# A change to a kernel

A Trainium2 kernel in raw Bass. Each change is traced through the code before it is run; then its result is given, and at the end why.

## The kernel

This version passes the check below. Parts that the changes do not touch are left out, as marked.

~~~python
from contextlib import ExitStack
import concourse.bass as bass
from concourse import mybir
F32 = mybir.dt.float32
F32R = mybir.dt.float32r
BF16 = mybir.dt.bfloat16
I32 = mybir.dt.int32
ALU = mybir.AluOpType
ACT = mybir.ActivationFunctionType
AX_X = mybir.AxisListType.X
P = 128
RING = 3
HEADS, DH, RANK = 16, 16, 32
# ... lines 14 to 16 left out
IN, SCORES, PROBS, CROSS, FFN = range(5)
LAST_SKEW = FFN
# ... lines 19 to 21 left out
class Batch:
    def __init__(self, at, skew):
        self.n = at - skew
        self.slot = self.n % RING
        self.turn = self.n // RING
    def chunks_done(self, order, c):
# ... lines 28 to 37 stand in the diff
    es = ExitStack()
    with es:
        def sb(name, shape, dt=F32):
            return es.enter_context(nc.sbuf_tensor(name, shape, dt))
        def ps(name, shape, dt=F32):
            return es.enter_context(nc.psum_tensor(name, shape, dt))
        def sem(name):
            return es.enter_context(nc.semaphore(name))
        ident = sb("ident", [P, P])
        identb = sb("identb", [P, P], BF16)
        mask_s = sb("mask_s", [P, 4, P], BF16)
        mask_t = sb("mask_t", [P, 4, P], BF16)
        ones_row = sb("ones_row", [1, P])
        neg_half = sb("neg_half", [P, NT])
# ... lines 52 to 65 stand in the diff
        bq_fold = sb("bq_fold", [P, KC])
        c1 = sb("c1", [P, C])
# ... lines 68 to 74 stand in the diff
        row_max = sb("row_max", [P, NT, 2, HEADS // 2])
        shift_parts = sb("shift_parts", [HEADS, 2, T], F32R)
        shift = shift_parts[:, 1, :].bitcast(F32)
        v_pad = [sb(f"v_pad{r}", [P, NT, HEADS, VW]) for r in range(RING)]
        p = [sb(f"p{c}", [P, 1024]) for c in range(6)]
        yu = sb("yu", [P, HEADS // 4, T])
        yu_flat = yu[:].rearrange("p a b -> p (a b)")
# ... lines 82 to 96 stand in the diff
        sum1 = sb("sum1", [P, NT, C])
        sum2 = sb("sum2", [P, NT, C])
        rows = sum2[0:1, :, :]
        sum3 = sb("sum3", [P, NT, C])
        bn = [sb(f"bn{i}", [P, NT, 6]) for i in range(3)]
# ... lines 102 to 108 left out
        x1T = sb("x1T", [P, KC, T])
# ... lines 110 to 117 left out
        x2T = sb("x2T", [P, KC, 1 + T])
# ... lines 119 to 121 left out
        k_act = [sb("k_act_" + part, [P, KC, T], F32R) for part in ("hi", "lo")]
        r_tanh = sb("r_tanh", [P, NT, C])
# ... lines 124 to 126 left out
        k_act_f32 = x1T
        x3 = sum3
        parts_dram = [[nc.dram_tensor(f"parts_dram{s}_{r}", [KC * P, 2, T], F32, kind="Internal").ap()
                       for r in range(RING)] for s in range(2)]
        ps_s = ps("ps_s", [P, 1024])
        ps_t = ps("ps_t", [P, 1024])
        ps_o = ps("ps_o", [P, NT, 512])
        ps_m = [ps(f"ps_m{i}", [P, 512]) for i in range(2)]
# ... lines 135 to 148 stand in the diff
        yu_ready = [sem(f"yu_ready{c}") for c in range(2)]
        v_ = sems("xT_lo", "yT_lo", "q_lo", "k_lo", "o_inverse", "y_ready", "shift_done", "shift_hi", "shift_lo",
                  "s2_max_done", "s2_neg_done", "s2_rec_done", "a_ready", "sum1_done", "sum2_done", "sum3_done",
                  "gated_done", "xr_ready", "xk_ready", "xk_lo", "k_act_lo")
        bn_done = [sem(f"bn_done{i}") for i in range(3)]
        mv_done = [sem(f"mv_done{i}") for i in range(3)]
        g_ = sems("x_c_ready", "x1p_ready", "dx_done", "xr_lo")
        var_done = [sem(f"var_done{i}") for i in range(3)]
        rstd_done = [sem(f"rstd_done{i}") for i in range(3)]
        neg_mean_done = [sem(f"neg_mean_done{i}") for i in range(3)]
        offset_done = [sem(f"offset_done{i}") for i in range(3)]
        x_loaded = sem("x_loaded")
        parts_saved = [[sem(f"parts_saved{s}_{r}") for r in range(RING)] for s in range(2)]
        stack_loaded = [sem(f"stack_loaded{r}") for r in range(RING)]
        shift_loaded = [sem(f"shift_loaded{r}") for r in range(RING)]
        ctx_loaded = sem("ctx_loaded")
# ... lines 165 to 172 stand in the diff
        consts_ready = sem("consts_ready")
        consts_step = sem("consts_step")
        dve_consts = sem("dve_consts")
        ident_ready = sem("ident_ready")
# ... lines 177 to 194 stand in the diff
            return ps_m[WHERE[what][0]]
        def bank_free(pe, what, at):
            bank, i = WHERE[what]
            users = BANK_USERS[bank]
            for back in range(1, 3 * len(users)):
                j = (i - back) % len(users)
                _, skew, read = users[j]
                at_j = at + (i - back - j) // len(users)
                if live(at_j, skew):
                    pe.wait_ge(read, Batch(at_j, skew).n + 1)
                    break
            return ps_m[bank]
# ... lines 207 to 218 left out
        def flat(t):
            return t[:].rearrange("p a b -> p (a b)")
        def live(at, skew):
            return 0 <= Batch(at, skew).n < B
        def run_steps(step, ahead=0, between=None):
            for t in range(B + LAST_SKEW + ahead):
                step(t)
                if t == 0 and between:
# ... lines 227 to 245 stand in the diff
            for i, v in enumerate((bo, proj_b)):
                sp.dma_start(rows[:, i, :], v.rearrange("(o c) -> o c", o=1)).then_inc(small_loaded, 16)
            sp.dma_start(mask_i[:], mask_in.rearrange("(m o) -> m o", o=1)).then_inc(small_loaded, 16)
# ... lines 249 to 256 stand in the diff
                at = at - 1
                b = Batch(at, IN)
                if live(at, PROBS):
                    c = Batch(at, PROBS)
                    wait(sp, v_["sum1_done"], c.n)
                    sp.dma_start(x_res[:], tokens(x, c.n).rearrange("(j p) c -> p j c", p=P)).then_inc(x_res_loaded, 16)
                if live(at, IN):
                    if b.n == 0:
                        sp.wait_ge(consts_ready, 1)
                    if b.n >= RING:
                        before_it = Batch(at - 3, IN)
                        sp.wait_ge(t_filled, before_it.chunks_done(T_ORDER, T_ORDER[-1]))
                    for s, ready, which in ((0, "q_lo", (0, 0, 1)), (1, "k_lo", (0, 1, 0))):
                        sp.wait_ge(v_[ready], b.n + 1)
                        sp.dma_start(parts_dram[s][b.slot].rearrange("(a p) w t -> p a w t", p=P), parts[s][:].bitcast(F32)) \
                            .then_inc(parts_saved[s][b.slot], 16)
                        sp.wait_ge(parts_saved[s][b.slot], b.dma_count(1))
                        for g in range(2):
                            for row, part in enumerate(which):
                                src = parts_dram[s][b.slot].rearrange("(j g d) w t -> g w d j t", g=2, d=DH)[g, part]
                                r0 = 64 * g + DH * row
                                sp.dma_start(stack[s][b.slot][r0:r0 + DH].bitcast(F32), src) \
# ... lines 279 to 286 stand in the diff
                    for g in range(2):
                        for part in range(2):
                            r0 = 64 * g + ONES_ROW + part
                            sp.dma_start(stack[0][c.slot][r0:r0 + 1].bitcast(F32),
                                         shift_parts[8 * g:8 * g + 8, part, :].bitcast(F32)).then_inc(shift_loaded[c.slot], 16)
                if live(at, FFN):
                    c = Batch(at, FFN)
                    for j in range(NT):
                        sp.wait_ge(x3_ready[j], c.n + 1)
                        sp.dma_start(tokens(out, c.n)[j * P:(j + 1) * P, :], x3[:, j, :]).then_inc(out_saved, 16)
            run_steps(step, ahead=1)
            sp.wait_ge(out_saved, 16 * NT * B)
        @block.tensor
        def _(pe):
            bank_no = [0]
# ... lines 302 to 337 stand in the diff
                                            raw["Wq"][:, a, k * P:(k + 1) * P], lsr_prod[:, a, :], start=True, stop=True)
            last.then_inc(setup_filled, 1)
            bank = setup_bank()
            for a in range(KC):
# ... lines 342 to 352 stand in the diff
                        last = nc.tensor.matmul(bank[:, k * C:(k + 1) * C], raw["Wxk"][:, a, k * P:(k + 1) * P],
                                                raw["Wxq"][:, a, :], start=(a == 0), stop=(a == KC - 1))
                last.then_inc(setup_filled, 1)
# ... lines 356 to 362 stand in the diff
                                         start=(a == 0 and e == 0), stop=False)
                nc.tensor.matmul(bank[:, 0:C], ones_row[:], rows[:, 0, :], start=False, stop=True).then_inc(setup_filled, 1)
                bank = setup_bank()
                nc.tensor.matmul(bank[:, 0:C], ones_row[:], rows[:, 1, :], start=True, stop=True).then_inc(setup_filled, 1)
                assert bank_no[0] == SETUP_TOTAL
                pe.wait_ge(setup_taken, SETUP_TOTAL)
            def turn_tiles(bank, src):
                for k in range(KC):
                    for j in range(NT):
                        last = nc.tensor.transpose(bank[:, k * T + j * P:k * T + (j + 1) * P],
                                                   src[:, j, k * P:(k + 1) * P], ident[:])
                return last
            def rows_out(bank, w, src):
                n = src.shape[-1]
                for a in range(KC):
                    for k in range(KC):
                        last = nc.tensor.matmul(bank[:, a * n:(a + 1) * n], w[:, k, a * P:(a + 1) * P], src[:, k, :],
                                                start=(k == 0), stop=(k == KC - 1))
                return last
            def tokens_out(bank, src, w, tiles=NT, rows=P):
                for j in range(tiles):
                    for k in range(KC):
                        last = nc.tensor.matmul(bank[0:rows, j * C:(j + 1) * C], src[:, k, j * P:j * P + rows], w[:, k, :],
                                                start=(k == 0), stop=(k == KC - 1))
                return last
# ... lines 388 to 403 left out
            def scores(b, c, target, free, free_count, done, left, right, mask):
                wait(pe, free, free_count)
# ... lines 406 to 427 left out
                last.then_inc(done, 1)
            def step(at):
                A, Sb, Pb, X, F = (Batch(at, s) for s in range(5))
                on = [live(at, s) for s in range(5)]
                def S(c):
                    if on[SCORES]:
                        if c == S_ORDER[0]:
                            pe.wait_ge(stack_loaded[Sb.slot], Sb.dma_count(12))
                        prev, count = before(S_ORDER, c, Sb)
                        scores(Sb, c, ps_s, max_done[prev], count, s_filled, stack[0], stack[1], mask_s)
                def Tr(c):
                    if on[PROBS]:
                        if c == T_ORDER[0]:
                            pe.wait_ge(shift_loaded[Pb.slot], Pb.dma_count(4))
                        prev, count = before(T_ORDER, c, Pb)
                        scores(Pb, c, ps_t, exp_done[prev], count, t_filled, stack[1], stack[0], mask_t)
                def PV(half):
# ... lines 445 to 447 left out
                    wait(pe, v_["y_ready"], b.n)
# ... lines 449 to 452 left out
                    for g in (2 * half, 2 * half + 1):
                        at_g = T * (g % 2)
                        for tile in range(NT):
                            for j in range(4):
                                h = 4 * g + j
                                c = 2 + g if tile == 0 else half
                                width = T - tile * P
                                at_h = column(c, h)
                                last = nc.tensor.matmul(ps_o[VW * j:VW * (j + 1), half, at_g + T - width:at_g + T],
                                                        v_pad[b.slot][:, tile, h, :], p[c][:, at_h:at_h + width],
# ... lines 463 to 472 stand in the diff
                    for i in range(NT):
                        for g in range(HEADS // 4):
                            last = nc.tensor.transpose(ps_o[:, i, g * P:(g + 1) * P], yu[:, g, i * P:(i + 1) * P], ident[:])
                    last.then_inc(filled["f_yu"], 1)
                S(0)
                Tr(0)
                if on[CROSS]:
                    bank = bank_free(pe, "yT", at)
                    pe.wait_ge(v_["y_ready"], X.n + 1)
                    turn_tiles(bank, y[:].rearrange("p j h d -> p j (h d)")).then_inc(filled["f_yT"], 1)
                S(2)
                if on[IN]:
                    bank = bank_free(pe, "q", at)
                    pe.wait_ge(v_["xT_lo"], A.n + 1)
                    rows_out_split(bank, "Wq", xT[A.slot]).then_inc(filled["f_q"], 1)
                Tr(2)
                if on[CROSS]:
                    bank = bank_free(pe, "z1", at)
                    pe.wait_ge(v_["yT_lo"], X.n + 1)
                    tokens_out_split(bank, yT, "Wo").then_inc(filled["f_z1"], 1)
                S(3)
                Tr(3)
                if on[FFN]:
                    bank = bank_free(pe, "x2T", at)
                    pe.wait_ge(a_["x2_ready"], F.n + 1)
                    turn_tiles(bank, x2).then_inc(filled["f_x2T"], 1)
                if on[IN]:
                    bank = bank_free(pe, "k", at)
                    rows_out_split(bank, "Wk", xT[A.slot]).then_inc(filled["f_k"], 1)
                S(1)
                Tr(1)
                if on[CROSS]:
                    bank = bank_free(pe, "x1T", at)
                    pe.wait_ge(a_["x1_ready"], X.n + 1)
                    turn_tiles(bank, x1).then_inc(filled["f_x1T"], 1)
                if on[SCORES]:
                    bank = bank_free(pe, "v", at)
                    pe.wait_ge(v_["xT_lo"], Sb.n + 1)
                    tokens_out_split(bank, xT[Sb.slot], "Wv").then_inc(filled["f_v"], 1)
                S(4)
                Tr(4)
                if on[CROSS]:
                    bank = bank_free(pe, "s2", at)
                    pe.wait_ge(a_["x1T_ready"], X.n + 1)
                    pe.wait_ge(a_["kxT_ready"], X.n + 1)
# ... lines 518 to 522 left out
                if on[FFN]:
                    bank = bank_free(pe, "k3", at)
                    pe.wait_ge(v_["xk_lo"], F.n + 1)
                    rows_out_split(bank, "Wkf", xk).then_inc(filled["f_k3"], 1)
                S(5)
                Tr(5)
                if on[FFN]:
                    bank = bank_free(pe, "r3", at)
                    pe.wait_ge(g_["xr_lo"], F.n + 1)
                    tokens_out_split(bank, xr, "Wr").then_inc(filled["f_r3"], 1)
                if on[CROSS]:
                    bank = bank_free(pe, "g", at)
                    pe.wait_ge(v_["a_ready"], X.n + 1)
                    for k in range(KC):
                        last = nc.tensor.matmul(bank[0:M, 0:C], a_nrm[:, k, :], wT["Wp"][:, k, :],
                                                start=(k == 0), stop=(k == KC - 1))
                    last.then_inc(filled["f_g"], 1)
                if on[SCORES]:
                    bank = bank_free(pe, "mT", at)
                    pe.wait_ge(max_done[5], Sb.n + 1)
                    for i in range(NT):
                        last = nc.tensor.transpose(bank[0:HEADS, i * P:(i + 1) * P],
# ... lines 545 to 557 stand in the diff
                    tokens_out_split(bank, k_act, "Wvf").then_inc(filled["f_v3"], 1)
                if on[CROSS]:
                    bank = bank_free(pe, "z2", at)
                    pe.wait_ge(a_["g_ready"], X.n + 1)
                    pe.wait_ge(a_["vx_ready"], X.n + 1)
                    for j in range(NT):
                        last = nc.tensor.matmul(bank[:, j * C:(j + 1) * C], vx[X.slot][:, j * P:(j + 1) * P], g_sb[:],
                                                start=True, stop=True)
                    last.then_inc(filled["f_z2"], 1)
# ... lines 567 to 577 stand in the diff
            def step(at):
                A, Sb, Pb, X, F = (Batch(at, s) for s in range(5))
                on = [live(at, s) for s in range(5)]
                def exp(c):
                    if not on[PROBS]:
                        return
                    act.wait_ge(t_filled, Pb.chunks_done(T_ORDER, c))
                    half = c if c in NARROW else (c - 2) // 2
                    wait(act, o_filled[half], Pb.n)
                    nc.scalar.activation(p[c][:], ps_t[:], ACT.Exp).then_inc(exp_done[c], 1)
                def split_hi(b, s, name, bias, what):
                    act.wait_ge(filled["f_" + what], b.n + 1)
                    prev = Batch(at - 1, IN)
                    if prev.n >= 0:
                        act.wait_ge(parts_saved[s][prev.slot], prev.dma_count(1))
# ... lines 593 to 597 left out
                def normalise(i, b, dst, src, done):
                    act.wait_ge(offset_done[i], b.n + 1)
                    for j in range(NT):
                        last = nc.scalar.activation(dst[:, j, :], src[:, j, :], ACT.Identity, bias=offset[i][:, j:j + 1],
                                                    scale=rstd[i][:, j:j + 1])
                    last.then_inc(a_[done], 1)
                def take_out(half):
                    if on[PROBS]:
                        act.wait_ge(o_filled[half], Pb.n + 1)
                        wait(act, filled["f_yu"], Pb.n)
# ... lines 608 to 616 stand in the diff
                    act.wait_ge(filled["f_yT"], X.n + 1)
                    wait(act, filled["f_z1"], X.n)
                    nc.scalar.copy(flat(yT[0]), bank_of("yT")[:]).then_inc(a_["yT_hi"], 1)
                if live(at - 1, CROSS):
                    wait(act, v_["sum3_done"], X1.n)
                    normalise(1, X1, x2, sum2, "x2_ready")
                if on[IN]:
                    split_hi(A, 0, "q_hi", [bq_fold[:, a:a + 1] for a in range(KC)], "q")
                exp(2)
                if live(at - 1, FFN):
# ... lines 627 to 630 left out
                if on[FFN]:
                    act.wait_ge(filled["f_x2T"], F.n + 1)
                    wait(act, v_["xr_ready"], F.n)
                    nc.scalar.copy(x2T[:, :, 1:1 + T], bank_of("x2T")[:].rearrange("p (a b) -> p a b", a=KC)) \
                        .then_inc(a_["x2T_ready"], 1)
# ... lines 636 to 638 left out
                if on[CROSS]:
                    wait(act, filled["f_x1T"], X.n)
                    normalise(0, X, x1, sum1, "x1_ready")
                exp(1)
                if on[FFN]:
                    act.wait_ge(v_["xk_ready"], F.n + 1)
                    wait(act, filled["f_k3"], F.n)
                    nc.scalar.copy(xk[0][:], xk_f32).then_inc(a_["xk_hi"], 1)
                if on[CROSS]:
                    act.wait_ge(filled["f_x1T"], X.n + 1)
                    wait(act, filled["f_s2"], X.n)
                    wait(act, v_["k_act_lo"], F.n)
                    nc.scalar.copy(flat(x1T), bank_of("x1T")[:]).then_inc(a_["x1T_ready"], 1)
                if on[SCORES]:
                    act.wait_ge(filled["f_v"], Sb.n + 1)
                    wait(act, o_filled[1], Sb.n - 2)
# ... lines 655 to 658 left out
                if on[FFN]:
                    act.wait_ge(v_["xr_ready"], F.n + 1)
                    wait(act, filled["f_r3"], F.n)
                    nc.scalar.copy(flat(xr[0]), flat(xr_f32)).then_inc(a_["xr_hi"], 1)
                exp(4)
                if on[CROSS]:
                    act.wait_ge(v_["s2_neg_done"], X.n + 1)
                    wait(act, v_["a_ready"], X.n)
# ... lines 667 to 670 left out
                if on[FFN]:
                    act.wait_ge(filled["f_k3"], F.n + 1)
                    wait(act, filled["f_v3"], F.n)
                    nc.scalar.activation(flat(k_act_f32), bank_of("k3")[:], ACT.Relu).then_inc(a_["k_relu_done"], 1)
# ... lines 675 to 679 left out
                if on[FFN]:
                    act.wait_ge(filled["f_r3"], F.n + 1)
                    wait(act, v_["sum3_done"], F.n)
                    nc.scalar.activation(flat(r_tanh), bank_of("r3")[:], ACT.Tanh, scale=0.5) \
                        .then_inc(a_["r_tanh_done"], 1)
                if on[FFN]:
                    act.wait_ge(a_["k_act_ready"], F.n + 1)
                    wait(act, filled["f_v3"], F.n)
                    nc.scalar.copy(flat(k_act[0]), flat(k_act_f32)).then_inc(a_["k_act_hi"], 1)
                if on[CROSS]:
                    act.wait_ge(filled["f_g"], X.n + 1)
                    wait(act, filled["f_z2"], X.n)
# ... lines 692 to 701 stand in the diff
                    wait(act, filled["f_s2"], Pb.n - 2)
                    nc.scalar.copy(flat(kxT[Pb.slot]), bank_of("kx")[:, 0:KC * M]).then_inc(a_["kxT_ready"], 1)
                if on[PROBS]:
                    act.wait_ge(filled["f_vx"], Pb.n + 1)
                    wait(act, filled["f_z2"], Pb.n - 2)
                    nc.scalar.copy(vx[Pb.slot][:], bank_of("vx")[0:M, 0:C]).then_inc(a_["vx_ready"], 1)
            act.wait_ge(setup_taken, SETUP_FIRST)
            run_steps(step, ahead=1)
        @block.vector
        def _(dve):
            taken, splits = [0], [0]
            def setup_take():
# ... lines 714 to 727 stand in the diff
            for r in range(RING):
                nc.vector.memset(v_pad[r][:, :, :, DH:VW], 0.0).then_inc(v_zeroed, 1)
# ... lines 730 to 765 stand in the diff
                on = [live(at, s) for s in range(5)]
                def row_maxima(c):
                    if not on[SCORES]:
                        return
                    dve.wait_ge(s_filled, Sb.chunks_done(S_ORDER, c))
                    if c == S_ORDER[0]:
                        wait(dve, filled["f_mT"], Sb.n)
# ... lines 773 to 786 left out
                def stats(i, b, src, summed):
                    dve.wait_ge(summed, b.n + 1)
                    wait(dve, mv_done[i], b.n)
# ... lines 790 to 793 left out
                    wait(dve, offset_done[i], b.n)
# ... lines 795 to 798 left out
                def attention_out():
# ... lines 800 to 803 left out
                    wait(dve, filled["f_yT"], X.n)
# ... lines 805 to 808 left out
                def mix(dst, mu, ready):
                    for k in range(KC):
                        last = nc.vector.scalar_tensor_tensor(dst[:, k, :], dx[:, k, :], cols[:, mu, k:k + 1],
                                                              x2T[:, k, 0:T], op0=ALU.mult, op1=ALU.add)
                    last.then_inc(v_[ready], 1)
                def low_of(value, t, hi, lo):
                    dve.wait_ge(a_[hi], F.n + 1)
                    nc.vector.tensor_tensor(t[1][:], value[:], t[0][:].bitcast(F32), ALU.subtract).then_inc(v_[lo], 1)
                def turned_lo(b, what, dst, used):
                    dve.wait_ge(a_[what + "_hi"], b.n + 1)
                    wait(dve, *used)
# ... lines 820 to 826 stand in the diff
                if live(at - 1, FFN):
                    stats(2, Batch(at - 1, FFN), sum3, v_["sum3_done"])
                if on[CROSS]:
                    turned_lo(X, "yT", yT, (filled["f_z1"], X.n))
                row_maxima(2)
                if on[IN]:
                    split_lo(A, 0, "q_hi", "q_lo", [bq_fold[:, a:a + 1] for a in range(KC)], "q")
                if on[CROSS]:
                    dve.wait_ge(filled["f_z1"], X.n + 1)
                    dve.wait_ge(g_["x_c_ready"], X.n + 1)
                    wait(dve, a_["x1_ready"], X.n)
                    nc.vector.tensor_tensor(flat(sum1), bank_of("z1")[:], flat(x_res), ALU.add) \
                        .then_inc(v_["sum1_done"], 1)
# ... lines 840 to 852 left out
                if on[CROSS]:
                    dve.wait_ge(filled["f_s2"], X.n + 1)
                    wait(dve, v_["s2_neg_done"], X.n)
                    nc.vector.tensor_reduce(s2_max[:], bank_of("s2")[:, 0:NT * M].rearrange("p (j m) -> p j m", j=NT),
                                            AX_X, ALU.max).then_inc(v_["s2_max_done"], 1)
                    dve.wait_ge(v_["s2_max_done"], X.n + 1)
                    wait(dve, a_["a_exp_done"], X.n)
                    nc.vector.tensor_scalar(s2_neg[:], s2_max[:], -XSCALE, None, ALU.mult) \
                        .then_inc(v_["s2_neg_done"], 1)
                if on[CROSS]:
                    dve.wait_ge(a_["a_exp_done"], X.n + 1)
                    wait(dve, v_["a_ready"], X.n)
                    nc.vector.reciprocal(s2_rec[:], s2_sum[:]).then_inc(v_["s2_rec_done"], 1)
                    dve.wait_ge(v_["s2_rec_done"], X.n + 1)
                    wait(dve, filled["f_g"], X.n)
# ... lines 868 to 871 left out
                if on[SCORES]:
                    dve.wait_ge(filled["f_mT"], Sb.n + 1)
                    prev = Batch(at - 1, SCORES)
                    if prev.n >= 0:
                        dve.wait_ge(shift_loaded[prev.slot], prev.dma_count(4))
                    nc.vector.tensor_scalar(shift, bank_of("mT")[0:HEADS, 0:T], -1.0, None, ALU.mult) \
                        .then_inc(v_["shift_done"], 1)
                if on[FFN]:
                    low_of(k_act_f32, k_act, "k_act_hi", "k_act_lo")
                if on[SCORES]:
                    dve.wait_ge(v_["shift_done"], Sb.n + 1)
                    nc.vector.tensor_copy(shift_parts[:, 0, :], shift).then_inc(v_["shift_hi"], 1)
                    dve.wait_ge(v_["shift_hi"], Sb.n + 1)
                    nc.vector.tensor_tensor(shift_parts[:, 1, :], shift, shift_parts[:, 0, :].bitcast(F32),
                                            ALU.subtract).then_inc(v_["shift_lo"], 1)
                if on[FFN]:
                    dve.wait_ge(filled["f_v3"], F.n + 1)
                    dve.wait_ge(a_["r_tanh_done"], F.n + 1)
                    nc.vector.scalar_tensor_tensor(flat(gated), flat(r_tanh), 1.0, bank_of("v3")[:],
                                                   op0=ALU.add, op1=ALU.mult).then_inc(v_["gated_done"], 1)
                if on[CROSS]:
                    dve.wait_ge(filled["f_z2"], X.n + 1)
                    dve.wait_ge(g_["x1p_ready"], X.n + 1)
                    wait(dve, a_["x2_ready"], X.n)
                    nc.vector.tensor_tensor(flat(sum2), bank_of("z2")[:], flat(x1p), ALU.add) \
                        .then_inc(v_["sum2_done"], 1)
                if on[FFN]:
                    dve.wait_ge(v_["gated_done"], F.n + 1)
                    wait(dve, out_saved, F.n * (16 * NT))
# ... lines 901 to 906 left out
        def _(pool):
            done = [0]
            def link(ins):
                done[0] += 1
                ins.then_inc(consts_step, 1)
                pool.wait_ge(consts_step, done[0])
            g = nc.gpsimd
            link(g.memset(ident[:], 0.0))
            g.affine_select(out=ident[:], in_=ident[:], compare_op=ALU.not_equal, fill=1.0, base=0,
                            pattern=[[-1, P]], channel_multiplier=1).then_inc(ident_ready, 1)
            pool.wait_ge(ident_ready, 1)
# ... lines 918 to 935 left out
            g.memset(x2T[:, :, 0:1], 0.0).then_inc(consts_ready, 1)
            pool.wait_ge(setup_taken, SETUP_TOTAL)
            def inverse_deviation(i, b):
                pool.wait_ge(mv_done[i], b.n + 1)
                wait(pool, (a_["x1_ready"], a_["x2_ready"], x3_ready[1])[i], b.n)
# ... lines 941 to 947 left out
            def step(at):
                A, Sb, Pb, X, F = (Batch(at, s) for s in range(5))
# ... lines 950 to 958 left out
                if on[FFN]:
                    pool.wait_ge(a_["x2T_ready"], F.n + 1)
                    wait(pool, v_["xr_ready"], F.n)
                    g.tensor_tensor(dx[:], x2T[:, :, 1:1 + T], x2T[:, :, 0:T], ALU.subtract) \
                        .then_inc(g_["dx_done"], 1)
                if on[FFN]:
                    pool.wait_ge(a_["xr_hi"], F.n + 1)
                    g.tensor_tensor(xr[1][:], xr_f32[:], xr[0][:].bitcast(F32), ALU.subtract) \
                        .then_inc(g_["xr_lo"], 1)
                if on[CROSS]:
                    pool.wait_ge(a_["x1_ready"], X.n + 1)
                    pool.wait_ge(filled["f_x1T"], X.n + 1)
                    g.tensor_tensor(x1p[:], x1[:], pb_rep[:].unsqueeze(1).to_broadcast([P, NT, C]), ALU.add) \
                        .then_inc(g_["x1p_ready"], 1)
# ... lines 973 to 983 stand in the diff
    from concourse import mybir as _mybir
# ... lines 985 to 992 stand in the diff
    args.append(nc.dram_tensor("out_x", shape, _mybir.dt.float32, kind="ExternalOutput").ap())
    decoder_layer(nc, *args)
    r = run_bass_kernel_spmd(nc, [arrays], core_ids=[0])
    return r.results[0]["out_x"]
~~~

## The check

Each version is built for the chip and then run in the instruction-level simulator with its race detector on. The run must end, and the outputs must be finite and agree with the reference within bounds. A version can fail by a data race, a semaphore race, a deadlock, NaN or inf, wrong values, a read of memory that it has not written, or a refusal by the build. The simulator fills memory that was never written with NaN and refuses most reads of bytes that still belong to an earlier tile.

## Change 1, to the kernel above

~~~diff
--- before.py
+++ after.py
@@ -28,10 +28,10 @@
         return len(order) * self.n + order.index(c) + 1
     def dma_count(self, dmas):
         return (self.turn + 1) * (16 * dmas)
-def decoder_layer(nc, x, ctx_in, mask_in, Wq, bq, Wk, bk, Wv, bv, Wo, bo, Wq_lsr, Wk_lsr,
-                  qkv_w, proj_w, proj_b, W_r, W_k, W_v, mu_r, mu_k, out):
+def decoder_layer(nc, x, x_turned, ctx_turned, mask_in, Wq, bq, WkT, bk, WvT, bv, WoT, bo, Wq_lsr_turned, Wk_lsr_turned,
+                  Wxq, Wxk, WxvT, WpT, proj_b, WrT, WkfT, WvfT, mu_r, mu_k, out):
     B, T, C = x.shape
-    M = ctx_in.shape[1]
+    M = ctx_turned.shape[2]
     NT, KC = T // P, C // P
     XSCALE = float(C // XATTN_HEADS) ** -0.5
     assert NT == 2 and KC == 2 and M <= P and C == HEADS * DH
@@ -52,14 +52,13 @@
         eps = sb("eps", [P, NT])
         minus_one = sb("minus_one", [P, NT])
         pause = sb("pause", [P, 1])
-        raw_names = ["Wk", "Wq", "Wv", "Wo", "Wxv", "Wp", "Wr", "Wkf", "Wvf", "Wxq", "Wxk"]
-        raw_dram = {"Wq": Wq, "Wk": Wk, "Wv": Wv, "Wo": Wo, "Wxq": qkv_w[0:C, :], "Wxk": qkv_w[C:2 * C, :],
-                    "Wxv": qkv_w[2 * C:3 * C, :], "Wp": proj_w, "Wr": W_r, "Wkf": W_k, "Wvf": W_v}
-        turned_names = ["Wk", "Wv", "Wo", "Wxv", "Wp", "Wr", "Wkf", "Wvf"]
-        SPLIT = ("Wq", "Wk", "Wv", "Wo", "Wr", "Wkf", "Wvf")
-        wT = {n: sb("T_" + n, [P, KC, C]) for n in turned_names if n not in SPLIT}
-        w_hi = {n: sb("hi_" + n, [P, KC, C], F32R) for n in SPLIT}
-        w_lo = {n: sb("lo_" + n, [P, KC, C], F32R) for n in SPLIT}
+        raw_names = ["Wq", "Wk", "Wv", "Wo", "Wr", "Wkf", "Wvf", "Wxq", "Wxk"]
+        weight_dram = {"Wq": Wq, "Wk": WkT, "Wv": WvT, "Wo": WoT, "Wxq": Wxq, "Wxk": Wxk, "Wxv": WxvT, "Wp": WpT,
+                       "Wr": WrT, "Wkf": WkfT, "Wvf": WvfT}
+        SPLIT = ("Wk", "Wv", "Wo", "Wr", "Wkf", "Wvf")
+        wT = {n: sb("T_" + n, [P, KC, C]) for n in ("Wxv", "Wp")}
+        w_hi = {n: sb("hi_" + n, [P, KC, C], F32R) for n in ("Wq",) + SPLIT}
+        w_lo = {n: sb("lo_" + n, [P, KC, C], F32R) for n in ("Wq",) + SPLIT}
         wx_fold = sb("wx_fold", [P, KC, C])
         cols = sb("cols", [P, 5, KC])
         BQ, BK, BV, MUR, MUK = range(5)
@@ -68,7 +67,7 @@
         pb_rep = sb("pb_rep", [P, C])
         mask_i = sb("mask_i", [M, 1], I32)
         keep = sb("keep", [M, 1])
-        x_in = sb("x_in", [P, NT, C])
+        x_in = sb("x_in", [P, KC, T])
         xT = [[sb(f"xT_{part}{r}", [P, KC, T], F32R) for part in ("hi", "lo")] for r in range(RING)]
         parts = [sb(f"parts{s}", [P, KC, 2, T], F32R) for s in range(2)]
         stack = [[sb(f"stack{s}_{r}", [P, HEADS // 2, T], F32R) for r in range(RING)] for s in range(2)]
@@ -82,15 +81,13 @@
         lsrT = yu_flat[0:RANK, 0:512].rearrange("r (s a p) -> r s a p", s=2, a=KC)
         lsr_prod = yu_flat[:, 512:768].rearrange("p (a b) -> p a b", a=KC)
         bv_rep = yu_flat[:, 768:1024].rearrange("p (a b) -> p a b", a=KC)
-        lsr = p[5][:, 512:640].rearrange("p (s a r) -> p s a r", s=2, a=KC)
         block_diag = p[5][:, 640:768]
         raw = {n: p[i // 2][:, 512 * (i % 2):512 * (i % 2) + 512].rearrange("p (a c) -> p a c", a=KC)
                for i, n in enumerate(raw_names)}
         o_rec = sb("o_rec", [P, NT, HEADS])
         y = sb("y", [P, NT, HEADS, DH])
         yT = [sb("yT_" + part, [P, KC, T], F32R) for part in ("hi", "lo")]
-        ctx_sb = sb("ctx_sb", [M, C])
-        ctxT = sb("ctxT", [P, KC, M])
+        ctxT = [sb(f"ctxT{r}", [P, KC, M]) for r in range(2)]
         kxT = [sb(f"kxT{r}", [P, KC, M]) for r in range(RING)]
         vx = [sb(f"vx{r}", [M, C]) for r in range(RING)]
         x_res = sb("x_res", [P, NT, C])
@@ -135,14 +132,14 @@
         setup_banks = [t for w in (ps_s, ps_t) for t in (w[:, 0:512], w[:, 512:1024])] + [ps_o[:, 0, :], ps_o[:, 1, :]]
         def sems(*names):
             return {n: sem(n) for n in names}
-        filled = sems(*["f_" + n for n in ("xT", "q", "k", "v", "mT", "yT", "z1", "x1T", "s2", "g", "z2", "ctxT",
+        filled = sems(*["f_" + n for n in ("q", "k", "v", "mT", "yT", "z1", "x1T", "s2", "g", "z2",
                                            "kx", "vx", "x2T", "k3", "r3", "v3", "yu")])
         s_filled, t_filled = sem("s_filled"), sem("t_filled")
         o_filled = [sem(f"o_filled{c}") for c in range(2)]
         exp_done = [sem(f"exp_done{c}") for c in range(6)]
         a_ = sems("xT_hi", "q_hi", "k_hi", "v_ready", "yT_hi", "x1T_ready", "a_exp_done", "g_ready",
                   "vx_ready", "x2T_ready", "k_relu_done", "r_tanh_done", "k_act_ready", "xk_hi", "xr_hi", "k_act_hi",
-                  "ctxT_ready", "kxT_ready",
+                  "kxT_ready",
                   "x1_ready", "x2_ready")
         x3_ready = [sem(f"x3_ready{j}") for j in range(NT)]
         max_done = [sem(f"max_done{c}") for c in range(6)]
@@ -165,8 +162,9 @@
         x_res_loaded = sem("x_res_loaded")
         out_saved = sem("out_saved")
         loaded_first, loaded_rest = sem("loaded_first"), sem("loaded_rest")
-        raw_loaded = {n: (loaded_first, 16 * 2) if i < 2 else (loaded_rest, 16 * (len(raw_names) - 2))
-                      for i, n in enumerate(raw_names)}
+        weight_names = raw_names + ["Wxv", "Wp"]
+        weight_loaded = {n: (loaded_first, 16 * 2) if i < 2 else (loaded_rest, 16 * (len(weight_names) - 2))
+                         for i, n in enumerate(weight_names)}
         lsr_loaded = sem("lsr_loaded")
         bias_loaded = sem("bias_loaded")
         small_loaded = sem("small_loaded")
@@ -177,18 +175,19 @@
         block_diag_ready = sem("block_diag_ready")
         v_zeroed = sem("v_zeroed")
         w_split = sem("w_split")
+        w_ready = sem("w_ready")
         setup_filled = sem("setup_filled")
         setup_taken = sem("setup_taken")
         def wait(eng, s, count):
             if count > 0:
                 eng.wait_ge(s, count)
         BANK_USERS = [
-            [("xT", IN, v_["xT_lo"]), ("z1", CROSS, v_["sum1_done"]), ("x2T", FFN, a_["x2T_ready"]),
+            [("q", IN, v_["q_lo"]), ("x2T", FFN, a_["x2T_ready"]),
              ("x1T", CROSS, a_["x1T_ready"]), ("s2", CROSS, a_["a_exp_done"]), ("r3", FFN, a_["r_tanh_done"]),
-             ("mT", SCORES, v_["shift_done"]), ("v3", FFN, v_["gated_done"]), ("kx", PROBS, a_["kxT_ready"])],
-            [("yT", CROSS, v_["yT_lo"]), ("q", IN, v_["q_lo"]), ("k", IN, v_["k_lo"]),
+             ("mT", SCORES, v_["shift_done"]), ("z2", CROSS, v_["sum2_done"]), ("vx", PROBS, a_["vx_ready"])],
+            [("yT", CROSS, v_["yT_lo"]), ("z1", CROSS, v_["sum1_done"]), ("k", IN, v_["k_lo"]),
              ("v", SCORES, a_["v_ready"]), ("k3", FFN, a_["k_relu_done"]), ("g", CROSS, a_["g_ready"]),
-             ("ctxT", PROBS, a_["ctxT_ready"]), ("z2", CROSS, v_["sum2_done"]), ("vx", PROBS, a_["vx_ready"])],
+             ("v3", FFN, v_["gated_done"]), ("kx", PROBS, a_["kxT_ready"])],
         ]
         WHERE = {u[0]: (bank, i) for bank in range(2) for i, u in enumerate(BANK_USERS[bank])}
         def bank_of(what):
@@ -227,19 +226,20 @@
                     between()
         @block.sync
         def _(sp):
-            sp.dma_start(lsr[:, 0], Wq_lsr.rearrange("(a h) d r -> (h d) a r", a=KC)).then_inc(lsr_loaded, 16)
-            sp.dma_start(lsr[:, 1], Wk_lsr.rearrange("(a h) d r -> (h d) a r", a=KC)).then_inc(lsr_loaded, 16)
+            for i, v in enumerate((Wq_lsr_turned, Wk_lsr_turned)):
+                sp.dma_start(lsrT[:, i], v.rearrange("r (a h) d -> r a (h d)", a=KC)).then_inc(lsr_loaded, 16)
             def load_weight(n):
-                sp.dma_start(raw[n], raw_dram[n].rearrange("(a p) c -> p a c", p=P)).then_inc(raw_loaded[n][0], 16)
+                dst = raw[n] if n in raw else wT[n][:]
+                sp.dma_start(dst, weight_dram[n].rearrange("(a p) c -> p a c", p=P)).then_inc(weight_loaded[n][0], 16)
             def load_column(i, v, loaded):
                 with nc.allow_non_contiguous_dma(reason="256 values to a column"):
                     sp.dma_start(cols[:, i, :], v.rearrange("(a p) -> p a", p=P)).then_inc(loaded, 16)
-            for n in raw_names[:2]:
+            for n in weight_names[:2]:
                 load_weight(n)
-            sp.dma_start(x_in[:], x[0, :, :].rearrange("(j p) c -> p j c", p=P)).then_inc(x_loaded, 16)
+            sp.dma_start(x_in[:], x_turned[0, :, :].rearrange("(k p) t -> p k t", p=P)).then_inc(x_loaded, 16)
             load_column(BQ, bq, bias_loaded)
             load_column(BK, bk, bias_loaded)
-            for n in raw_names[2:]:
+            for n in weight_names[2:]:
                 load_weight(n)
             for i, v in ((BV, bv), (MUR, mu_r), (MUK, mu_k)):
                 load_column(i, v, small_loaded)
@@ -249,8 +249,8 @@
             def tokens(ap, n):
                 return ap[n, :, :]
             def load_x(b):
-                wait(sp, filled["f_xT"], b.n)
-                sp.dma_start(x_in[:], tokens(x, b.n).rearrange("(j p) c -> p j c", p=P)).then_inc(x_loaded, 16)
+                wait(sp, v_["xT_lo"], b.n)
+                sp.dma_start(x_in[:], tokens(x_turned, b.n).rearrange("(k p) t -> p k t", p=P)).then_inc(x_loaded, 16)
             def step(at):
                 if live(at, IN) and at > 0:
                     load_x(Batch(at, IN))
@@ -279,8 +279,9 @@
                                     .then_inc(stack_loaded[b.slot], 16)
                 if live(at, SCORES):
                     c = Batch(at, SCORES)
-                    wait(sp, filled["f_ctxT"], c.n)
-                    sp.dma_start(ctx_sb[:], tokens(ctx_in, c.n)).then_inc(ctx_loaded, 16)
+                    wait(sp, filled["f_vx"], c.n - 1)
+                    sp.dma_start(ctxT[c.n % 2][:], tokens(ctx_turned, c.n).rearrange("(k p) m -> p k m", p=P)) \
+                        .then_inc(ctx_loaded, 16)
                 if live(at, SCORES):
                     c = Batch(at, SCORES)
                     sp.wait_ge(v_["shift_lo"], c.n + 1)
@@ -302,36 +303,17 @@
             def setup_bank():
                 n = bank_no[0]
                 bank_no[0] += 1
-                if n >= len(setup_banks):
-                    pe.wait_ge(setup_taken, n + 1 - len(setup_banks))
-                return setup_banks[n % len(setup_banks)]
-            pe.wait_ge(ident_ready, 1)
+                return setup_banks[n]
             pe.wait_ge(lsr_loaded, 32)
             bank = setup_bank()
-            for s in range(2):
-                for a in range(KC):
-                    i = s * KC + a
-                    last = nc.tensor.transpose(bank[0:RANK, i * P:(i + 1) * P], lsr[:, s, a, :], ident[:])
-            last.then_inc(setup_filled, 1)
-            def turn_weight(n):
-                bank = setup_bank()
-                pe.wait_ge(*raw_loaded[n])
-                for k in range(KC):
-                    for a in range(KC):
-                        last = nc.tensor.transpose(bank[:, k * C + a * P:k * C + (a + 1) * P],
-                                                   raw[n][:, a, k * P:(k + 1) * P], ident[:])
-                last.then_inc(setup_filled, 1)
-            turn_weight("Wk")
-            bank = setup_bank()
-            pe.wait_ge(setup_taken, 1)
             for a in range(KC):
                 last = nc.tensor.matmul(bank[:, a * P:(a + 1) * P], lsrT[:, 0, a, :], lsrT[:, 1, a, :],
                                         start=True, stop=True)
             last.then_inc(setup_filled, 1)
-            pe.wait_ge(*raw_loaded["Wq"])
+            pe.wait_ge(*weight_loaded["Wq"])
             pe.wait_ge(bias_loaded, 16 * 2)
             bank = setup_bank()
-            pe.wait_ge(setup_taken, 3)
+            pe.wait_ge(setup_taken, 1)
             for k in range(KC):
                 for a in range(KC):
                     last = nc.tensor.matmul(bank[:, k * C + a * P:k * C + (a + 1) * P],
@@ -342,11 +324,9 @@
                 last = nc.tensor.matmul(bank[:, a:a + 1], lsr_prod[:, a, :], cols[:, BQ, a:a + 1], start=True, stop=True)
             last.then_inc(setup_filled, 1)
             pe.wait_ge(setup_taken, SETUP_FIRST)
+            pe.wait_ge(w_ready, 1)
             def other_weights():
-                for n in turned_names[1:]:
-                    turn_weight(n)
-                for n in ("Wxq", "Wxk"):
-                    pe.wait_ge(*raw_loaded[n])
+                pe.wait_ge(*weight_loaded["Wxk"])
                 bank = setup_bank()
                 for k in range(KC):
                     for a in range(KC):
@@ -356,7 +336,7 @@
                 bank = setup_bank()
                 pe.wait_ge(dve_consts, 1)
                 pe.wait_ge(consts_ready, 1)
-                pe.wait_ge(setup_taken, 7)
+                pe.wait_ge(w_ready, len(SPLIT))
                 for a in range(KC):
                     for e, part in enumerate((w_hi["Wo"], w_lo["Wo"])):
                         nc.tensor.matmul(bank[:, 0:C], bv_rep[:, a, :], part[:, a, :].bitcast(F32),
@@ -463,10 +443,6 @@
                                                         start=(tile == 0 and g == 2 * half), stop=(tile == 1),
                                                         skip_group_check=True)
                     last.then_inc(o_filled[half], 1)
-                if on[IN]:
-                    bank = bank_free(pe, "xT", at)
-                    pe.wait_ge(x_loaded, (A.n + 1) * 16)
-                    turn_tiles(bank, x_in).then_inc(filled["f_xT"], 1)
                 if on[CROSS]:
                     pe.wait_ge(yu_ready[0], X.n + 1)
                     pe.wait_ge(yu_ready[1], X.n + 1)
@@ -545,13 +521,6 @@
                                                    row_max[:, i].rearrange("p g j -> p (g j)"), ident[:])
                     last.then_inc(filled["f_mT"], 1)
                 PV(0)
-                if on[PROBS]:
-                    bank = bank_free(pe, "ctxT", at)
-                    pe.wait_ge(ctx_loaded, (Pb.n + 1) * 16)
-                    for k in range(KC):
-                        last = nc.tensor.transpose(bank[:, k * M:(k + 1) * M], ctx_sb[:, k * P:(k + 1) * P],
-                                                   ident[0:M, 0:M])
-                    last.then_inc(filled["f_ctxT"], 1)
                 if on[FFN]:
                     bank = bank_free(pe, "v3", at)
                     pe.wait_ge(v_["k_act_lo"], F.n + 1)
@@ -567,11 +536,11 @@
                 PV(1)
                 if on[PROBS]:
                     bank = bank_free(pe, "kx", at)
-                    pe.wait_ge(a_["ctxT_ready"], Pb.n + 1)
-                    rows_out(bank, wx_fold, ctxT).then_inc(filled["f_kx"], 1)
+                    pe.wait_ge(ctx_loaded, (Pb.n + 1) * 16)
+                    rows_out(bank, wx_fold, ctxT[Pb.n % 2]).then_inc(filled["f_kx"], 1)
                 if on[PROBS]:
                     bank = bank_free(pe, "vx", at)
-                    tokens_out(bank, ctxT, wT["Wxv"], tiles=1, rows=M).then_inc(filled["f_vx"], 1)
+                    tokens_out(bank, ctxT[Pb.n % 2], wT["Wxv"], tiles=1, rows=M).then_inc(filled["f_vx"], 1)
             run_steps(step, between=other_weights)
         @block.scalar
         def _(act):
@@ -608,9 +577,9 @@
                         nc.scalar.copy(yu_flat[:, half * 512:(half + 1) * 512], ps_o[:, half, :]) \
                             .then_inc(yu_ready[half], 1)
                 if on[IN]:
-                    act.wait_ge(filled["f_xT"], A.n + 1)
+                    act.wait_ge(x_loaded, (A.n + 1) * 16)
                     wait(act, filled["f_v"], A.n - 2)
-                    nc.scalar.copy(flat(xT[A.slot][0]), bank_of("xT")[:]).then_inc(a_["xT_hi"], 1)
+                    nc.scalar.copy(flat(xT[A.slot][0]), flat(x_in)).then_inc(a_["xT_hi"], 1)
                 X1, F1 = Batch(at - 1, CROSS), Batch(at - 1, FFN)
                 exp(0)
                 if on[CROSS]:
@@ -692,10 +661,6 @@
                     nc.scalar.activation(g_sb[:], bank_of("g")[0:M, 0:C], ACT.Copy, scale=keep[:]) \
                         .then_inc(a_["g_ready"], 1)
                 take_out(0)
-                if on[PROBS]:
-                    act.wait_ge(filled["f_ctxT"], Pb.n + 1)
-                    wait(act, filled["f_vx"], Pb.n)
-                    nc.scalar.copy(flat(ctxT), bank_of("ctxT")[:, 0:KC * M]).then_inc(a_["ctxT_ready"], 1)
                 take_out(1)
                 if on[PROBS]:
                     act.wait_ge(filled["f_kx"], Pb.n + 1)
@@ -714,14 +679,15 @@
                 n = taken[0]
                 dve.wait_ge(setup_filled, n + 1)
                 taken[0] += 1
-                return setup_banks[n % len(setup_banks)]
-            def split_bank(n):
-                bank = setup_take()
-                nc.vector.tensor_copy(flat(w_hi[n]), bank).then_inc(w_split, 1)
+                return setup_banks[n]
+            def split(n, value, done):
+                nc.vector.tensor_copy(flat(w_hi[n]), value).then_inc(w_split, 1)
                 splits[0] += 1
                 dve.wait_ge(w_split, splits[0])
-                nc.vector.tensor_tensor(flat(w_lo[n]), bank, flat(w_hi[n]).bitcast(F32), ALU.subtract) \
-                    .then_inc(setup_taken, 1)
+                nc.vector.tensor_tensor(flat(w_lo[n]), value, flat(w_hi[n]).bitcast(F32), ALU.subtract).then_inc(done, 1)
+            def split_loaded(n):
+                dve.wait_ge(*weight_loaded[n])
+                split(n, raw[n].rearrange("p a c -> p (a c)"), w_ready)
             def copy_bank(dst):
                 bank = setup_take()
                 nc.vector.tensor_copy(dst, bank[:, 0:dst.shape[-1]]).then_inc(setup_taken, 1)
@@ -730,36 +696,33 @@
             dve.wait_ge(v_zeroed, RING)
             for r in range(RING):
                 nc.vector.memset(v_pad[r][:, :, :, DH:DH + 1], 1.0).then_inc(v_zeroed, 1)
-            dve.wait_ge(ident_ready, 1)
-            bank = setup_take()
-            nc.vector.tensor_copy(yu_flat[0:RANK, 0:512], bank[0:RANK, :]).then_inc(setup_taken, 1)
-            split_bank("Wk")
             bank = setup_take()
             dve.wait_ge(block_diag_ready, 1)
             for a in range(KC):
                 last = nc.vector.scalar_tensor_tensor(lsr_prod[:, a, :], bank[:, a * P:(a + 1) * P], float(RANK) ** -0.5,
                                                       block_diag, op0=ALU.mult, op1=ALU.mult)
             last.then_inc(setup_taken, 1)
-            split_bank("Wq")
+            split_loaded("Wk")
+            split("Wq", setup_take(), setup_taken)
             copy_bank(bq_fold[:])
             assert taken[0] == SETUP_FIRST
             dve.wait_ge(setup_taken, SETUP_FIRST)
+            dve.wait_ge(w_ready, 1)
             def other_weights():
                 dve.wait_ge(small_loaded, 16 * 6)
                 nc.vector.tensor_scalar(keep[:], mask_i[:], 0.0, None, ALU.not_equal)
+                dve.wait_ge(ident_ready, 1)
                 for a in range(KC):
                     last = nc.vector.tensor_scalar(bv_rep[:, a, :], ident[:], 0.0, cols[:, BV, a:a + 1], ALU.mult, ALU.add)
                 last.then_inc(dve_consts, 1)
-                for n in turned_names[1:]:
-                    if n in SPLIT:
-                        split_bank(n)
-                    else:
-                        copy_bank(flat(wT[n]))
+                for n in SPLIT[1:]:
+                    split_loaded(n)
                 copy_bank(flat(wx_fold))
                 copy_bank(c1[:])
                 copy_bank(pb_rep[:])
                 assert taken[0] == SETUP_TOTAL
                 dve.wait_ge(setup_taken, SETUP_TOTAL)
+                dve.wait_ge(w_ready, len(SPLIT))
                 dve.wait_ge(consts_ready, 1)
             def step(at):
                 A, Sb, Pb, X, F = (Batch(at, s) for s in range(5))
@@ -820,7 +783,10 @@
                     nc.vector.tensor_tensor(flat(dst[1]), bank_of(what)[:], flat(dst[0]).bitcast(F32), ALU.subtract) \
                         .then_inc(v_[what + "_lo"], 1)
                 if on[IN]:
-                    turned_lo(A, "xT", xT[A.slot], (filled["f_v"], A.n - 2))
+                    dve.wait_ge(a_["xT_hi"], A.n + 1)
+                    wait(dve, filled["f_v"], A.n - 2)
+                    nc.vector.tensor_tensor(flat(xT[A.slot][1]), flat(x_in), flat(xT[A.slot][0]).bitcast(F32),
+                                            ALU.subtract).then_inc(v_["xT_lo"], 1)
                 if on[CROSS]:
                     attention_out()
                 row_maxima(0)
@@ -973,11 +939,17 @@
                 if on[CROSS]:
                     inverse_deviation(1, X)
             run_steps(step, ahead=1)
-SETUP_FIRST = 5
-SETUP_TOTAL = SETUP_FIRST + 7 + 3
-_INS = ['x', 'ctx_1024', 'mask_S2_ik0', 'L0_attn_Wq', 'L0_attn_bq', 'L0_attn_Wk', 'L0_attn_bk', 'L0_attn_Wv',
-        'L0_attn_bv', 'L0_attn_Wo', 'L0_attn_bo', 'L0_attn_Wq_lsr', 'L0_attn_Wk_lsr', 'L0_xattn_qkv_w',
-        'L0_xattn_proj_w', 'L0_xattn_proj_b', 'L0_ffn_W_r', 'L0_ffn_W_k', 'L0_ffn_W_v', 'L0_ffn_mu_r', 'L0_ffn_mu_k']
+SETUP_FIRST = 3
+SETUP_TOTAL = SETUP_FIRST + 3
+_INS = {'x': ('x', None), 'x_turned': ('x', (0, 2, 1)), 'ctx_turned': ('ctx_1024', (0, 2, 1)),
+        'mask': ('mask_S2_ik0', None), 'Wq': ('L0_attn_Wq', None), 'bq': ('L0_attn_bq', None),
+        'WkT': ('L0_attn_Wk', (1, 0)), 'bk': ('L0_attn_bk', None), 'WvT': ('L0_attn_Wv', (1, 0)),
+        'bv': ('L0_attn_bv', None), 'WoT': ('L0_attn_Wo', (1, 0)), 'bo': ('L0_attn_bo', None),
+        'Wq_lsr_turned': ('L0_attn_Wq_lsr', (2, 0, 1)), 'Wk_lsr_turned': ('L0_attn_Wk_lsr', (2, 0, 1)),
+        'Wxq': ('L0_xattn_qkv_w', None, 0), 'Wxk': ('L0_xattn_qkv_w', None, 1), 'WxvT': ('L0_xattn_qkv_w', (1, 0), 2),
+        'WpT': ('L0_xattn_proj_w', (1, 0)), 'proj_b': ('L0_xattn_proj_b', None), 'WrT': ('L0_ffn_W_r', (1, 0)),
+        'WkfT': ('L0_ffn_W_k', (1, 0)), 'WvfT': ('L0_ffn_W_v', (1, 0)), 'mu_r': ('L0_ffn_mu_r', None),
+        'mu_k': ('L0_ffn_mu_k', None)}
 def kernel(**inputs):
     import numpy as np
     import concourse.bacc as bacc
@@ -985,8 +957,11 @@
     from concourse.bass_utils import run_bass_kernel_spmd
     nc = bacc.Bacc("TRN2", target_bir_lowering=False, num_devices=1)
     arrays, args = {}, []
-    for name in _INS:
-        a = np.ascontiguousarray(inputs[name])
+    for name, (source, axes, *third) in _INS.items():
+        a = np.asarray(inputs[source])
+        if third:
+            a = a[256 * third[0]:256 * third[0] + 256]
+        a = np.ascontiguousarray(a if axes is None else np.transpose(a, axes))
         arrays[f"in_{name}"] = a
         args.append(nc.dram_tensor(f"in_{name}", a.shape, _mybir.dt.from_np(a.dtype), kind="ExternalInput").ap())
     shape = np.shape(inputs['x'])
~~~

### Trace

1. Hunks in order.
- Signature: turned inputs. M is `ctx_turned.shape[2]`.
- Weights: `raw_names` has nine names. `Wxv` and `Wp` load straight into `wT`.
- `x_in` becomes [P, KC, T]. `lsr` goes, and `ctxT` becomes two buffers on `n % 2`.
- Semaphores: `f_xT`, `f_ctxT` and `ctxT_ready` go, `w_ready` comes, `raw_loaded` becomes `weight_loaded`.
- `BANK_USERS` reordered over two banks.
- SP: `lsrT` by DMA, `load_x` waits on `xT_lo`, ctx load waits on `f_vx` at `c.n - 1`.
- PE: setup transposes gone, `ident_ready` wait gone, x and ctx transposes gone.
- ACT and DVE: xT halves come from `x_in`, the splits of the names in `SPLIT` come from `raw`.
- Constants 3 and 6, `_INS` as a dictionary with transposes.

2. Layouts and arguments. Formerly `bank[:, k*C + a*P...]` took the transpose of `raw[n][:, a, kP..]`, so wT[p,k,c] = W[c, kP+p]. Now WT viewed as "(a p) c -> p a c" gives WT[kP+p, c], the same value. The lsr array [H, D, R] under (2,0,1) is [R, H, D], and "r (a h) d -> r a (h d)" gives [32, 2, 128], which fits `lsrT[:, i]`. `_INS` order matches the signature name by name. `third` is a non-empty list even for index 0, so Wxq gets rows 0:256, Wxk 256:512, Wxv 512:768. Values agree.

3. Setup counts. PE takes banks 0 (lsr), 1 (Wq), 2 (bq_fold), then 3 (wx_fold), 4 (c1), 5 (pb_rep): six banks for `SETUP_TOTAL` 6, no reuse. DVE takes lsr_prod, Wq and bq_fold, with `setup_taken` reaching 3, then three copies to 6. PE reads `lsr_prod` after `setup_taken` 1, which DVE posts with it. `w_ready` is 1 after Wk, 6 after the loop over `SPLIT[1:]`. PE needs 1 before k at step 0 and 6 before c1. `weight_loaded`: two names on `loaded_first` (32), nine on `loaded_rest` (144), with nine loads issued. `small_loaded` still has 3 + 2 + 1 = 6 loads. These numbers match.

4. Is `ident` read by PE before it is written? Step 0 has only IN on, and its q and k are matmuls with no transpose. Next PE runs `other_weights`, whose `pe.wait_ge(dve_consts, 1)` follows DVE's `dve.wait_ge(ident_ready, 1)`. The first transposes come at step 1 or later, so the removed wait is covered.

5. Do exp writes to `p` overrun `raw`? exp starts at step 2 after `t_filled`, and PE filled that after `pe.wait_ge(w_ready, len(SPLIT))` and its own reads of Wxq and Wxk. `raw` ends in the first half of p[4]; `block_diag` keeps p[5] 640:768. `Wxv` and `Wp` are read in steps after PE's wait of 144 on `loaded_rest`. No overlap of lifetimes is left.

6. x path. ACT waits `x_loaded` at (n+1)*16 and copies `x_in`; DVE waits `xT_hi` and reads both SBUF tensors, all starting at partition 0; F32R outputs are written by legal engines. SP's load for batch 1 waits `xT_lo` 1, which is behind both readers and behind the whole arrival of load 0. Thus `x_loaded` never has two loads outstanding. Sound, for load 2 as well.

7. Banks. PE issue order is yT, q, z1, x2T, k, x1T, v, s2, k3, r3, g, mT, v3, z2, kx, vx. Bank 0 lists q, x2T, x1T, s2, r3, mT, z2, vx; bank 1 lists yT, z1, k, v, k3, g, v3, kx. Both lists are in issue order. New waits, among others: k on `sum1_done`, where DVE needs f_z1, already issued, and pool's x_c from an x_res load SP issues one inner step earlier. v3 waits `g_ready`, and ACT reaches g after k_act_hi, which hangs on earlier fills. z2 waits `shift_done`; kx still waits `gated_done`, which needs f_v3 and r_tanh, both before; vx still waits `sum2_done` after f_z2. ACT's take_out(1) needs PV(1), issued before kx. No cycle appears.

8. ctxT bytes. Load n goes into slot n % 2 after `wait(sp, filled["f_vx"], c.n - 1)`. Load 2 waits for f_vx 1, so batch 0's kx and vx are past (matmuls complete in order). Load 3 waits 2. The buffer reuse itself is ordered.

9. Do the increments of `ctx_loaded` stay apart? There is one semaphore for two buffers: `.then_inc(ctx_loaded, 16)` on every load, and PE waits `pe.wait_ge(ctx_loaded, (Pb.n + 1) * 16)`. The old load n waited for f_ctxT n, and PE posted that only after load n-1 had landed whole. The new wait does less. Load 0: count -1, no wait. Load 1: count 0, again no wait. Load 2: f_vx 1 proves load 0 landed, and says nothing of load 1.

10. Does another SP wait prove load 0 landed before load 1 is issued? After load 0 (inner step 1) SP waits `shift_lo` 1, which comes from mT on scores of batch 0. At inner step 2 it waits `sum1_done` 0 (nothing), then q_lo and k_lo of batch 2 if live, then `parts_saved` for its own DMAs. PE's only use of ctx batch 0 is kx at the end of step 2, after its k matmul. None of those waits passes through `ctx_loaded`. So load 1 can be issued while load 0 is, as far as any ordering shows, still in flight.

11. What that means for the wait at 16. In the Trainium skill's DMA page, engines finish independently, two DMAs from one queue are not FIFO in completion, and two in flight on one semaphore can fill each other's count; its advice is one semaphore per in-flight slot. PE's wait of 16 for batch 0 can be met with some increments of load 1 while load 0 is partial. Middle trip: load n+1 waits f_vx n, batch n-1, so load n is again unproved when PE waits 16(n+1). The last pair is alike. The rest of the kernel keeps `stack_loaded`, `shift_loaded` and `parts_saved` per slot; here the slot split was made without that. It needs only B of at least 2.

12. Weighing. Layout, setup, `x_in`, banks and ctx buffer reuse hold on the printed lines. The `ctx_loaded` wait is not tied to one load's increments, on every schedule, since the ordering is missing in the program itself. In time load 0 would likely have landed, so values may well be right, but a race detector working from ordering should report the semaphore. The resulting unordered read of ctxT is the consequence, met at the same wait. Forecast: a semaphore race at `ctx_loaded`, first around PE's wait of 16 at step 2. The doubt left is whether the detector treats DMAs of one queue as ordered.

Verdict before the run: it fails with a semaphore race (chance of passing: 22 in 100).

### Result

The version failed with a semaphore race.

~~~text
SemaphoreRace: PE (I-10329) waits for semaphore $212 ctx_loaded >= 496, which can be met by SP (I-1118) (incremented it to 496) and also by SP (I-1131) (incremented it to 512): on hardware the wait may pass after either.
~~~

## Trying a fix

Step 9 of the trace found this fault, and steps 10 and 11 its reach. In the message, `ctx_loaded >= 496` is PE's wait for batch 30, since 31 * 16 = 496; I-1118 is load 30, and I-1131, reaching 512, is load 31 into the other `ctxT` slot.

~~~diff
--- before.py
+++ after.py
@@ -159,5 +159,5 @@
         stack_loaded = [sem(f"stack_loaded{r}") for r in range(RING)]
         shift_loaded = [sem(f"shift_loaded{r}") for r in range(RING)]
-        ctx_loaded = sem("ctx_loaded")
+        ctx_loaded = [sem(f"ctx_loaded{r}") for r in range(2)]
         x_res_loaded = sem("x_res_loaded")
         out_saved = sem("out_saved")
@@ -282,5 +282,5 @@
                     wait(sp, filled["f_vx"], c.n - 1)
                     sp.dma_start(ctxT[c.n % 2][:], tokens(ctx_turned, c.n).rearrange("(k p) m -> p k m", p=P)) \
-                        .then_inc(ctx_loaded, 16)
+                        .then_inc(ctx_loaded[c.n % 2], 16)
                 if live(at, SCORES):
                     c = Batch(at, SCORES)
@@ -537,5 +537,5 @@
                 if on[PROBS]:
                     bank = bank_free(pe, "kx", at)
-                    pe.wait_ge(ctx_loaded, (Pb.n + 1) * 16)
+                    pe.wait_ge(ctx_loaded[Pb.n % 2], (Pb.n // 2 + 1) * 16)
                     rows_out(bank, wx_fold, ctxT[Pb.n % 2]).then_inc(filled["f_kx"], 1)
                 if on[PROBS]:
~~~

Each slot now counts only its own loads: batch n waits for (n // 2 + 1) * 16. Load n + 2, the next on that semaphore, waits for `f_vx` n + 1, which PE posts after its wait for load n, so it cannot meet that wait. Two buffers and their overlap stay. One semaphore is added, likely within the 256 on the core, of which some are reserved. The main risk is another fault in the large change that this report hid; the traced lines show none. Chance of passing: 87 in 100.

The patched version passed the check.

The run confirms that separate semaphores per slot clear the report and that no other fault shows in the simulator; the patched version was not run on a chip. The patch cures the fault and adds no wait: both `ctxT` buffers and the early load stay, so only one more semaphore is spent. The three edits were tested only together. The text before the patch says that steps 10 and 11 found "its reach"; the message bears out the last pair only.

## Why change 1 failed

Until the change, `wait(sp, filled["f_ctxT"], c.n)` put PE's wait for a ctx load before the next load was issued. The looser `f_vx` wait took that away.

The deciding rule is in the Trainium skill's DMA page: the engines of a DMA finish independently, and two DMAs in flight on one semaphore can fill each other's count, so where a wait counts only the earlier of them, the later one needs its own semaphore, or has to be ordered after that wait or after the increments which it counts. On a chip kx and vx could read a partly landed `ctxT` (not run).

Earlier pairs are likely ordered. While `live(at, IN)` holds, SP waits on `parts_saved` for a later DMA of its own between two ctx loads. Before the last load no IN batch remains, if B is 32 (inferred from the numbers, not printed).

The trace in hindsight. Step 9, with the rule in step 11, decided it, from the code and the DMA page.
Step 12 placed the report "first around PE's wait of 16 at step 2"; the message gives 496, batch 30, at PE step 32.
Step 11's middle trip, "load n is again unproved", likely fails: the `parts_saved` wait covers a later 128-partition DMA, likely on all 16 engines, and the DMA page says such an increment lands after that engine's earlier writes. Step 10 dismissed that wait, so its claim for load 1 likely fails too when IN batch 2 is live, and with it step 11's claim that load 1 can help to meet "PE's wait of 16 for batch 0".
Step 10's "PE's only use of ctx batch 0 is kx" is false: vx reads `ctxT` too.
The doubt about same-queue DMAs is partly settled: they are not ordered outright.
The patched version passed with the semaphore split alone, which agrees with step 8: the reuse of the buffers was already ordered.

To carry over. When the wait before a repeated load is loosened, check the loads that share one completion semaphore. Those increments of a later load which the wait for the earlier load does not count must be ordered after that wait, or after the increments which it counts. Trace the last trips too, where waits of stages already finished drop out.
